# A change to a kernel

A Trainium2 kernel in Tile. Each change is traced through the code before it is run; then its result is given, and at the end why.

## The reference

~~~python
import numpy as np
import jax
import jax.numpy as jnp
def _softmax(x, axis=-1):
    return jax.nn.softmax(x, axis=axis)
def _gelu(x):
    return jax.nn.gelu(x, approximate=True)
def _silu(x):
    return jax.nn.silu(x)
def _sigmoid(x):
    return jax.nn.sigmoid(x)
def _layernorm(x, axis=-1, eps=1e-05):
    m = jnp.mean(x, axis=axis, keepdims=True)
    v = jnp.var(x, axis=axis, keepdims=True)
    return (x - m) / jnp.sqrt(v + eps)
def _scatter_add(tgt, idx, src, axis=0):
    return tgt.at[idx].add(src)
def _segment_sum(src, seg, n):
    return jax.ops.segment_sum(src, seg, n)
kernel_name = 'mk_xattn_seq_d1_seqx_r2_f32fa6'
def setup_inputs(seed: int=0):
    np.random.seed(seed)
    _w = jnp.asarray
    def _rec_inputs():
        import jax
        import jax.numpy as jnp
        _rk = jax.random.key(seed)
        x = -0.0001548 + 1 * jax.random.normal(jax.random.fold_in(_rk, 1), (2, 2048, 640), jnp.float32)
        _lenS = 2048 - jax.random.randint(jax.random.fold_in(_rk, 7), (2,), 0, max(1, 2048 // 4) + 1, jnp.int32)
        _lenS2 = 128 - jax.random.randint(jax.random.fold_in(_rk, 8), (2,), 0, max(1, 128 // 4) + 1, jnp.int32)
        _ctx_768P = jax.random.normal(jax.random.fold_in(_rk, 11), (2, 16, 384), jnp.float32)
        _ctx_768c = jax.random.dirichlet(jax.random.fold_in(_rk, 511), 0.3 * jnp.ones((16,), jnp.float32), (2, 128))
        _ctx_768t = jnp.einsum('bsk,bkd->bsd', _ctx_768c, _ctx_768P)
        _ctx_768t = _ctx_768t * jax.lax.rsqrt(jnp.mean(jnp.square(_ctx_768t)) + 1e-12) * 0.953939
        ctx_768 = 0.00141353 + 0.998943 * (_ctx_768t + 0.3 * jax.random.normal(jax.random.fold_in(_rk, 611), (2, 128, 384), jnp.float32))
        return (x, ctx_768)
    x, ctx_768 = _rec_inputs()
    def _L0_xattn_setup():
        import jax, jax.numpy as jnp
        import numpy as np
        HEADS = 8
        NUM_TOKENS = 4
        CROSS_ATTENTION_DIM = 384
        def _mha(q, k, v, heads=HEADS):
            B, Sq, H = q.shape
            Sk = k.shape[1]
            d = H // heads
            qh = q.reshape(B, Sq, heads, d).transpose(0, 2, 1, 3)
            kh = k.reshape(B, Sk, heads, d).transpose(0, 2, 1, 3)
            vh = v.reshape(B, Sk, heads, d).transpose(0, 2, 1, 3)
            scores = jnp.einsum('bhqd,bhkd->bhqk', qh, kh) * jnp.asarray(d, q.dtype) ** (-0.5)
            probs = jax.nn.softmax(scores, axis=-1)
            out = jnp.einsum('bhqk,bhkd->bhqd', probs, vh)
            return out.transpose(0, 2, 1, 3).reshape(B, Sq, H)
        key = jax.random.key(seed)
        ks = jax.random.split(key, 10)
        B, S, H, CAD, T = (4, 512, 640, CROSS_ATTENTION_DIM, NUM_TOKENS)
        sc = 0.02
        return {'hidden_states': jax.random.normal(ks[0], (B, S, H), jnp.float32), 'encoder_hidden_states': jax.random.normal(ks[1], (B, 77 + T, CAD), jnp.float32), 'Wq': jax.random.normal(ks[2], (H, H), jnp.float32) * sc, 'Wk': jax.random.normal(ks[3], (CAD, H), jnp.float32) * sc, 'Wv': jax.random.normal(ks[4], (CAD, H), jnp.float32) * sc, 'Wq_ca': jax.random.normal(ks[5], (T, H), jnp.float32) * sc, 'Wk_ca': jax.random.normal(ks[6], (CAD, H), jnp.float32) * sc, 'Wv_ca': jax.random.normal(ks[7], (CAD, H), jnp.float32) * sc, 'Wout': jax.random.normal(ks[8], (H, H), jnp.float32) * sc, 'b_out': jnp.zeros((H,), jnp.float32)}
    _L0_xattn_all = _L0_xattn_setup()
    _L0_xattn_in = {k: v for k, v in _L0_xattn_all.items() if k in ('Wq', 'Wk', 'Wv', 'Wq_ca', 'Wk_ca', 'Wv_ca', 'Wout', 'b_out')}
    del _L0_xattn_all
    return {'x': x, 'ctx_768': ctx_768, 'L0_xattn_Wq': _L0_xattn_in['Wq'], 'L0_xattn_Wk': _L0_xattn_in['Wk'], 'L0_xattn_Wv': _L0_xattn_in['Wv'], 'L0_xattn_Wq_ca': _L0_xattn_in['Wq_ca'], 'L0_xattn_Wk_ca': _L0_xattn_in['Wk_ca'], 'L0_xattn_Wv_ca': _L0_xattn_in['Wv_ca'], 'L0_xattn_Wout': _L0_xattn_in['Wout'], 'L0_xattn_b_out': _L0_xattn_in['b_out']}
def reference(x, ctx_768, L0_xattn_Wq, L0_xattn_Wk, L0_xattn_Wv, L0_xattn_Wq_ca, L0_xattn_Wk_ca, L0_xattn_Wv_ca, L0_xattn_Wout, L0_xattn_b_out):
    import jax
    import jax.numpy as jnp
    def _L0_xattn_ref(hidden_states, encoder_hidden_states, Wq, Wk, Wv, Wq_ca, Wk_ca, Wv_ca, Wout, b_out):
        import jax, jax.numpy as jnp
        import numpy as np
        HEADS = 8
        NUM_TOKENS = 4
        CROSS_ATTENTION_DIM = 384
        def _mha(q, k, v, heads=HEADS):
            B, Sq, H = q.shape
            Sk = k.shape[1]
            d = H // heads
            qh = q.reshape(B, Sq, heads, d).transpose(0, 2, 1, 3)
            kh = k.reshape(B, Sk, heads, d).transpose(0, 2, 1, 3)
            vh = v.reshape(B, Sk, heads, d).transpose(0, 2, 1, 3)
            scores = jnp.einsum('bhqd,bhkd->bhqk', qh, kh) * jnp.asarray(d, q.dtype) ** (-0.5)
            probs = jax.nn.softmax(scores, axis=-1)
            out = jnp.einsum('bhqk,bhkd->bhqd', probs, vh)
            return out.transpose(0, 2, 1, 3).reshape(B, Sq, H)
        residual = hidden_states
        unet_size = residual.shape[1]
        end_pos = encoder_hidden_states.shape[1] - NUM_TOKENS
        enc = encoder_hidden_states[:, :end_pos, :]
        ca = encoder_hidden_states[:, end_pos:, :]
        query = hidden_states @ Wq
        keyt = enc @ Wk
        valt = enc @ Wv
        hs = _mha(query, keyt, valt)
        ca_q1 = jnp.einsum('btc,th->bch', ca, Wq_ca)
        indices = np.linspace(0, CROSS_ATTENTION_DIM - 1, unet_size).astype(np.int64)
        ca_q1 = ca_q1[:, indices, :]
        ca_hs1 = _mha(ca_q1, residual, residual)
        ca_q2 = ca_hs1 @ Wq
        ca_k2 = ca @ Wk_ca
        ca_v2 = ca @ Wv_ca
        ca_hs2 = _mha(ca_q2, ca_k2, ca_v2)
        out = hs + ca_hs2
        out = out @ Wout + b_out
        out = out + residual
        return out
    x = _L0_xattn_ref(x, ctx_768, L0_xattn_Wq, L0_xattn_Wk, L0_xattn_Wv, L0_xattn_Wq_ca, L0_xattn_Wk_ca, L0_xattn_Wv_ca, L0_xattn_Wout, L0_xattn_b_out)
    return x
_drawn_inputs = setup_inputs
def setup_inputs(seed=0):
    import zlib
    import numpy as np
    out = dict(_drawn_inputs(seed))
    spreads = {'L0_xattn_b_out': (0.0, 0.1)}
    factors = {'L0_xattn_Wq': 7.813, 'L0_xattn_Wk': 7.767, 'L0_xattn_Wq_ca': 8.0, 'L0_xattn_Wk_ca': 8.0}
    for name, (base, spread) in spreads.items():
        noise = np.random.default_rng([zlib.crc32(name.encode()), seed]).standard_normal(out[name].shape)
        drawn = base * np.exp(spread * noise) if base else spread * noise
        out[name] = jnp.asarray(drawn.astype(out[name].dtype))
    for name, factor in factors.items():
        out[name] = (out[name] * factor).astype(out[name].dtype)
    return out
~~~

## The kernel

This version passes the check below. Parts that the changes do not touch are left out, as marked.

~~~python
from contextlib import ExitStack
import concourse.bass as bass
import concourse.tile as tile
from concourse import mybir
from concourse.masks import make_identity
from concourse._compat import with_exitstack
F32 = mybir.dt.float32
AF = mybir.ActivationFunctionType
ALU = mybir.AluOpType
AX = mybir.AxisListType
P = 128
HEADS = 8
T = 4
WITHIN = "within"
class TensorInOrder:
    def __init__(self, tc):
        self.tc, self.us = tc, 0.0
    def matmul(self, out, lhsT, rhs, **kw):
        ins = self.tc.nc.tensor.matmul(out, lhsT, rhs, **kw)
        self.tc.keep_in_program_order(ins)
        n = 1
        for size in rhs.shape[1:]:
            n *= size
        if min(lhsT.shape[0], lhsT.shape[1]) <= 32:
            self.us += (n / 1.2 + 97) / 2e3
        elif min(lhsT.shape[0], lhsT.shape[1]) <= 64:
            self.us += (n / 1.2 + 54) / 1e3
        else:
            self.us += 2 * max(n / 1.2, 109) / 1e3
    def transpose(self, out, in_, ident):
        ins = self.tc.nc.tensor.transpose(out, in_, ident)
        self.tc.keep_in_program_order(ins)
        self.us += 0.109
class Fill:
    def __init__(self, done, *parts):
        self.done, self.parts, self.open, self.us = done, list(parts), False, 0.0
    def add(self, *parts):
        self.parts += parts
    def blocked(self):
        return not self.parts or any(
            not w() if callable(w) else w not in self.done
            for w in getattr(self.parts[0], "needs", ())
        )
    def step(self, pe):
        if self.blocked():
            return False
        before = pe.us
        at = next(self.parts[0], self)
        self.us += pe.us - before
        self.open = at is WITHIN
        if at is self:
            self.parts.pop(0)
        return True
class Stage:
    def __init__(self, done, what, gen, *needs):
        self.done, self.what, self.gen, self.needs = done, what, gen, needs
    def __iter__(self):
        return self
    def __next__(self):
        self.needs = ()
        try:
            return next(self.gen)
        except StopIteration:
            self.done.add(self.what)
            raise
class Slots:
    def __init__(self, done, pool, number):
        self.done, self.pool = done, pool
        self.users = [set() for _ in range(number)]
    def free(self, n):
        return lambda: sum(u <= self.done for u in self.users) >= n
    def tile(self, shape, name, users):
        at = next(i for i, u in enumerate(self.users) if u <= self.done)
        self.users[at] = set(users)
        return self.pool.tile(shape, F32, tag=f"slot{at}", name=name)
class Mix:
    def __init__(self, pe, *fills):
        self.pe, self.fills, self.at = pe, [[f, w, f.us] for f, w in fills], None
    def step(self):
        if self.at is not None and self.at.open:
            return self.at.step(self.pe)
        for f, w, us in sorted(self.fills, key=lambda x: (x[0].us - x[2]) / x[1]):
            if f.step(self.pe):
                self.at = f
                return True
        return False
    def run(self, us=None):
        while us is None or us > 0:
            before = self.pe.us
            if not self.step():
                return 0.0
            if us is not None:
                us -= self.pe.us - before
        return us
    def until(self, done, what):
        while what not in done:
            for f, _, _ in self.fills:
                if any(getattr(p, "what", None) == what for p in f.parts):
                    while self.at is not None and self.at is not f and self.at.open:
                        self.at.step(self.pe)
                    self.at = f
                    if not f.step(self.pe):
                        assert what in done or self.step(), what
                    break
            else:
                assert what in done, what
@with_exitstack
def kernel_body(
# ... lines 109 to 121 left out
):
    nc = tc.nc
    pe = TensorInOrder(tc)
    B, S, H = x.shape
    NTOK, CAD = enc.shape[1], enc.shape[2]
    NK = NTOK - T
    D = H // HEADS
    NCH = H // P
    NCC = CAD // P
    NST = S // P
    NSB = S // 512
    HALF = H // 2
    SCALE = float(D) ** -0.5
    NUM, DEN = CAD - 1, S - 1
    T1 = T - 1
    Y = HEADS * T1
    D2 = 2 * D
    R = D2 - P
    G = 32
    ONE = Y + T
    const = ctx.enter_context(tc.tile_pool(name="const", bufs=1))
    xrow = ctx.enter_context(tc.tile_pool(name="xrow", bufs=3))
    xqp = ctx.enter_context(tc.tile_pool(name="xqp", bufs=1))
    hbm = ctx.enter_context(tc.tile_pool(name="hbm", bufs=2, space=bass.MemoryType.DRAM))
    done = set()
    slots = Slots(done, xqp, NSB + 1)
    ps_m = ctx.enter_context(tc.tile_pool(name="ps_m", bufs=3, space=bass.MemoryType.PSUM))
    ps_a = ctx.enter_context(tc.tile_pool(name="ps_a", bufs=1, space=bass.MemoryType.PSUM))
    matmul = pe.matmul
    transpose = pe.transpose
    ps_turns = [ps_m]
    ps_turn = [0]
    def mm_tile(name, pool=None):
        if pool is None:
            pool = ps_turns[ps_turn[0] % len(ps_turns)]
            ps_turn[0] += 1
        return pool.tile([P, 512], F32, tag="mm", name=name)
    on = ["A"]
    turn = [0]
    def evacuate(dst, src):
        turn[0] += 1
        if on[0][turn[0] % len(on[0])] == "A":
            nc.scalar.copy(dst, src)
        else:
            nc.vector.tensor_copy(dst, src)
    ident = const.tile([P, P], F32, name="ident")
    make_identity(nc, ident)
    def band(t, pattern, width, base=0):
        nc.gpsimd.memset(t, 1.0)
        nc.gpsimd.affine_select(
            out=t, in_=t, compare_op=ALU.is_ge, fill=0.0,
            base=base, pattern=pattern, channel_multiplier=1,
        )
        nc.gpsimd.affine_select(
            out=t, in_=t, compare_op=ALU.is_ge, fill=0.0,
            base=width - 1 - base, pattern=[[-a, n] for a, n in pattern], channel_multiplier=-1,
        )
    side = const.tile([P, 2], F32, name="side")
    band(side, [[-D, 2]], D)
    quarter = const.tile([P, 4], F32, name="quarter")
    band(quarter, [[-R, 4]], R)
    halves = const.tile([P, 2], F32, name="halves")
    nc.gpsimd.tensor_tensor(halves, quarter[:, :2], quarter[:, 2:], ALU.add)
    ones4 = const.tile([P, 4], F32, name="ones4")
    band(ones4, [[-G, 4]], 1, -ONE)
    ones = const.tile([P, 1], F32, name="ones")
    nc.vector.tensor_reduce(ones, ones4, AX.X, ALU.add)
    VH = 2 * R
    VR = D - VH
    side2 = const.tile([P, 2], F32, name="side2")
    band(side2, [[-VH, 2]], VH)
    eighth = const.tile([P, HEADS], F32, name="eighth")
    band(eighth, [[-VR, HEADS]], VR)
    s2f = const.tile([P, NCC, HEADS, T], F32, name="s2f")
    nc.gpsimd.memset(s2f, 0.0)
    wq_sb = const.tile([P, NCH, H], F32, name="wq_sb")
    wq4 = const.tile([P, NCH, P], F32, name="wq4")
    wout_sb = const.tile([P, NCH, H], F32, name="wout_sb")
    bias_sb = const.tile([P, H], F32, name="bias_sb")
    wyz = const.tile([P, B, 4, 2, G], F32, name="wyz")
    wyz4 = const.tile([P, B, 4, G], F32, name="wyz4")
    nc.gpsimd.memset(wyz, 0.0)
    nc.gpsimd.memset(wyz4, 0.0)
    kpad = const.tile([P, B, 3 * 4, NK], F32, name="kpad")
    vpad = [const.tile([P, HEADS, VH + 2 * VR], F32, name=f"vpad_{b}") for b in range(B)]
    y_sb = const.tile([P, NST, HEADS, G], F32, name="y_sb")
    w2_sb = const.tile([B * HEADS * T, H], F32, name="w2_sb")
    p2pad = const.tile([P, NCC, B, HEADS, T], F32, name="p2pad")
    cap = ctx.enter_context(tc.tile_pool(name="cap", bufs=1))
    small = ctx.enter_context(tc.tile_pool(name="small", bufs=3))
    sp_stack = ExitStack()
    sp = sp_stack.enter_context(tc.tile_pool(name="setup", bufs=1))
    STEPS = P * NUM // DEN + 1
    steps = sp.tile([P, NST, STEPS], F32, name="steps")
    nc.gpsimd.memset(steps, 1.0)
    first = sp.tile([P, NST], F32, name="first")
    for st in range(NST):
        q0 = st * P * NUM // DEN
        nc.vector.memset(first[:, st : st + 1], float(q0))
        nc.gpsimd.affine_select(
            out=steps[:, st], in_=steps[:, st], compare_op=ALU.is_ge, fill=0.0,
            base=NUM * P * st - DEN * (q0 + 1), pattern=[[-DEN, STEPS]], channel_multiplier=NUM,
        )
    counted = sp.tile([P, NST], F32, name="counted")
    nc.vector.tensor_reduce(counted, steps, AX.X, ALU.add)
    nc.vector.tensor_tensor(counted, counted, first, ALU.add)
    query = const.tile([P, NST], mybir.dt.uint32, name="query")
    nc.vector.tensor_copy(query, counted)
    ctx_sb = sp.tile([NTOK, B, CAD], F32, name="ctx_sb")
    nc.sync.dma_start(ctx_sb, enc.rearrange("b t c -> t b c"))
    wqca_sb = sp.tile([T, H], F32, name="wqca_sb")
    nc.sync.dma_start(wqca_sb, Wq_ca)
    def by_chunk(t):
        g = t.rearrange("p (c d) -> p c d", c=4)
        return g[:, :, :P], g[:, :, P:]
    def load_x(b, st, name):
        t = xrow.tile([P, H], F32, tag="x", name=f"{name}_{b}_{st}")
        nc.sync.dma_start(t, x[b, st * P : (st + 1) * P, :])
        return t
    def block_rows(name):
        return xrow.tile([P, 4 * H], F32, tag="xz", name=name, bufs=1)
    ca0 = const.tile([P, 2, CAD], F32, name="ca0")
    def load_ca(b):
        nc.gpsimd.memset(ca0, 0.0)
        for g in range(4):
            for u in range(2):
                row = G * g + Y
                nc.gpsimd.dma_start(ca0[row : row + T, u, :], enc[b, NK:, :])
    load_ca(0)
    def load_grouped(dst, w):
        nc.sync.dma_start(dst[:, :4, :], w.rearrange("(c r) n -> r c n", c=4)[:P])
        for g in range(4):
            nc.sync.dma_start(dst[R * g : R * (g + 1), 4, :], w[D2 * g + P : D2 * (g + 1), :])
    w_c = {}
    def load_w(name, w):
        w_c[name] = sp.tile([P, NCC, H], F32, tag="w", name=f"w_{name}", bufs=3)
        nc.sync.dma_start(w_c[name], w.rearrange("(c p) n -> p c n", p=P))
    rows_of = block_rows("xz").rearrange("p (k n) -> p k n", k=4)
    for st in range(4):
# ... lines 261 to 268 left out
    def columns(t, last):
        nc.vector.tensor_copy(
            last.rearrange("p n (g d) -> p n g d", g=4),
            t.rearrange("p n (g d) -> p n g d", g=4)[:, :, :, P:],
        )
        return lambda i, c: t[:, i, D2 * c : D2 * c + P] if c < 4 else last[:, i, :]
    ctxT = sp.tile([P, NCC, B, NTOK], F32, name="ctxT")
    caT = sp.tile([P, NCC, B * T], F32, name="caT")
    wqcaT = sp.tile([P, NCH, T], F32, name="wqcaT")
    def setup_first():
        for cc in range(NCC):
            pt = mm_tile(f"pt_ctx_{cc}")
            for b in range(B):
                transpose(
                    pt[:, b * NTOK : (b + 1) * NTOK], ctx_sb[:, b, cc * P : (cc + 1) * P], ident
                )
            evacuate(ctxT[:, cc, :, :].rearrange("p b t -> p (b t)"), pt[:, : B * NTOK])
        nc.vector.tensor_copy(
            caT.rearrange("p c (b t) -> p c b t", b=B), ctxT[:, :, :, NK:]
        )
        pw = mm_tile("pt_wqca")
        rest = sp.tile([T, P], F32, name="wqca_rest")
        nc.vector.tensor_copy(rest.rearrange("p (g d) -> p g d", g=4), by_chunk(wqca_sb)[1])
        for c in range(NCH):
            src = wqca_sb[:, D2 * c : D2 * c + P] if c < 4 else rest
            transpose(pw[:, c * T : (c + 1) * T], src, ident[:T, :T])
        nc.vector.tensor_copy(wqcaT.rearrange("p c t -> p (c t)"), pw[:, : NCH * T])
        spread_yz(wqcaT.rearrange("p (c x) t -> p c x t", x=1).to_broadcast([P, NCH, B, T]), Y)
    def spread_yz(w, k0):
        k1 = k0 + w.shape[3]
        for b in range(B):
            for j in range(2):
                nc.vector.tensor_scalar(
                    wyz[:, b, :, j, k0:k1], w[:, :4, b, :], side[:, j : j + 1], None, ALU.mult
                )
                nc.vector.tensor_scalar(
                    wyz4[:, b, 2 * j + 1, k0:k1], w[:, 4, b, :], halves[:, j : j + 1], None,
                    ALU.mult,
                )
    wq_of = columns(wq_sb, wq4)
    def setup_a2():
        mask = sp.tile([P, NCH, HEADS], F32, tag="mask", name="mask")
        nc.gpsimd.memset(mask, 0.0)
        for c in range(4):
            nc.gpsimd.tensor_copy(mask[:, c, 2 * c : 2 * c + 2], side)
        nc.gpsimd.tensor_copy(mask[:, 4, :].rearrange("p (g j) -> p g j", j=2)[:, :, 1], quarter)
        kca_of = columns(w_c["kca"], sp.tile([P, NCC, P], F32, tag="w4", name="kca4"))
        p2 = mm_tile("p2_kca")
        for c in range(NCH):
            for cc in range(NCC):
                matmul(
                    p2[:, c * B * T : (c + 1) * B * T],
                    kca_of(cc, c),
                    caT[:, cc, :],
                    start=(cc == 0),
                    stop=(cc == NCC - 1),
                )
        yield 4.0
        load_w("vca", Wv_ca)
        flat = sp.tile([P, NCH, B, T], F32, name="flat_kca")
        nc.vector.tensor_copy(flat.rearrange("p c b t -> p (c b t)"), p2[:, : NCH * B * T])
        diff = sp.tile([P, NCH, B, T1], F32, name="diff_kca")
        nc.vector.tensor_tensor(
            diff, flat[:, :, :, 1:], flat[:, :, :, :1].to_broadcast([P, NCH, B, T1]), ALU.subtract
        )
        blk = sp.tile([P, NCH, B, HEADS, T1], F32, tag="blk", name="blk_kca")
        for b in range(B):
            nc.vector.tensor_tensor(
                blk[:, :, b, :, :],
                diff[:, :, b, :].unsqueeze(2).to_broadcast([P, NCH, HEADS, T1]),
                mask.unsqueeze(3).to_broadcast([P, NCH, HEADS, T1]),
                ALU.mult,
            )
        pa = mm_tile("pa2", ps_a)
        for i in range(NCH):
            wqT = sp.tile([P, NCH, P], F32, tag="wqT", name=f"wqT_{i}", bufs=2)
            for c0, c1 in ((0, 4), (4, NCH)):
                pt = mm_tile(f"pt_wq_{i}_{c0}")
                for c in range(c0, c1):
                    transpose(
                        pt[:, (c - c0) * P : (c - c0 + 1) * P],
                        wq_of(i, c),
                        ident,
                    )
                evacuate(
                    wqT[:, c0:c1, :].rearrange("p c s -> p (c s)"), pt[:, : (c1 - c0) * P]
                )
            yield 1.5
            for c in range(NCH):
                matmul(
                    pa[:, i * B * Y : (i + 1) * B * Y],
                    wqT[:, c, :],
                    blk[:, c, :, :, :].rearrange("p b h t -> p (b h t)"),
                    start=(c == 0),
                    stop=(c == NCH - 1),
                )
            yield 1.5
        spread_yz(pa[:, : NCH * B * Y].rearrange("p (i b k) -> p i b k", i=NCH, b=B), 0)
    def setup_keys():
        load_w("v", Wv)
        k_of = columns(w_c["k"], sp.tile([P, NCC, P], F32, tag="w4", name="k4"))
        for c in range(NCH):
# ... lines 371 to 379 left out
            pk3 = pk[:, : B * NTOK].rearrange("p (b t) -> p b t", b=B)[:, :, :NK]
            for i in range(2 if c < 4 else 4):
                of = side[:, i : i + 1] if c < 4 else quarter[:, i : i + 1]
                nc.vector.tensor_scalar(kpad[:, :, 2 * c + i, :], pk3, of, None, ALU.mult)
            yield
    def setup_values():
# ... lines 386 to 393 left out
        vca = sp.tile([B * T, NCH * P], F32, name="vca")
        def spread(dst, src, u):
            s4 = src.rearrange("p (h d) -> p h d", h=4)
            d4 = dst[:, 4 * u : 4 * u + 4, :]
            evacuate(d4[:, :, :VH], s4[:, :, :VH])
            for j in range(2):
                evacuate(
                    d4.rearrange("p (g j) d -> p g j d", j=2)[
                        :, :, j, VH + VR * j : VH + VR * (j + 1)
                    ],
                    s4.rearrange("p (g j) d -> p g j d", j=2)[:, :, j, VH:],
                )
# ... lines 406 to 431 left out
        vcaT = sp.tile([P, NCH, B, T], F32, name="vcaT")
        evacuate(vcaT.rearrange("p c b t -> p (c b t)"), pt[:, : NCH * B * T])
        mask = sp.tile([P, NCH, HEADS], F32, tag="mask", name="mask_v")
# ... lines 435 to 438 left out
        blk = sp.tile([P, NCH, B, HEADS, T], F32, tag="blk", name="blk_vca")
# ... lines 440 to 461 left out
        for u in range(2):
# ... lines 463 to 466 left out
                    blk[:, c, :, :, :].rearrange("p b h t -> p (b h t)"),
                    wout_sb[:, c, u * HALF : (u + 1) * HALF],
                    start=(c == 0), stop=(c == NCH - 1),
                )
            evacuate(w2_sb[:, u * HALF : (u + 1) * HALF], pw[: B * HEADS * T, :HALF])
            yield
    late = ExitStack()
    pools = {}
    def open_late():
        for name, bufs in (("ea", 2), ("prod", 1), ("e", 2), ("ht", 5), ("eb", 1), ("pT", 1)):
            pools[name] = late.enter_context(tc.tile_pool(name=f"p_{name}", bufs=bufs))
    xt = {}
    blocks = [(b, sb) for b in range(B) for sb in range(NSB)]
    yz_of, o2_of, q_of, e_of, pT_of, early_of = {}, {}, {}, {}, {}, {}
    def x_tile(b, sb):
        users = [("yz", b, sb)] if (b, sb) not in xt else []
        users += [("q", b, sb)] if b == 0 or not users else []
        xt[b, sb] = slots.tile([P, 4, NCH, P], f"xt_{b}_{sb}", users)
        return xt[b, sb]
    def x_first():
        t = x_tile(0, 0)
        flat = t.rearrange("p k c s -> p (k c s)")
        for n in range(4 * NCH):
            k, c = divmod(n, NCH)
            if n % 4 == 0:
                pt = mm_tile(f"pt_x_{n // 4}")
            transpose(
                pt[:, n % 4 * P : (n % 4 + 1) * P], rows_of[:, k, c * P : (c + 1) * P], ident
            )
            if n % 4 == 3:
                evacuate(flat[:, (n - 3) * P : (n + 1) * P], pt)
    def x_block(b, sb):
        t = x_tile(b, sb)
        xi = block_rows(f"xi_{b}_{sb}")
        most = xi[:, : 4 * 4 * P].rearrange("p (c r a) -> p c r a", c=4, a=R)
        rest = xi[:, 4 * 4 * P :].rearrange("p (r a) -> p r a", a=R)
        v = x[b, 512 * sb : 512 * (sb + 1), :].rearrange("(r s) (c d) -> s c r d", s=R, c=4)
        for i in range(4):
            rows = slice(R * i, R * (i + 1))
            nc.sync.dma_start(most[rows], v[:, :, :, R * i : R * (i + 1)])
            nc.sync.dma_start(rest[rows], v[:, i, :, P:])
        for k in range(4):
            nc.vector.transpose(
                t[:, k, :4], most[:, :, 4 * k : 4 * (k + 1)].rearrange("p c r a -> p c (r a)")
            )
        nc.vector.transpose(t[:, :, 4], rest.rearrange("p (k r) a -> p k (r a)", k=4))
        yield
    def yz_block(b, sb):
        t = xt[b, sb]
        yz = yz_of[b, sb] = cap.tile([P, 2, 512], F32, tag="yz", name=f"yz_{b}_{sb}", bufs=NSB + 1)
        ps = [mm_tile(f"pyz_{b}_{sb}_{u}") for u in range(2)]
        for c in range(4):
            half = slice(2 * G * (c % 2), 2 * G * (c % 2 + 1))
            matmul(
                ps[c // 2][half, :], wyz[:, b, c, :, :].rearrange("p j k -> p (j k)"), t[:, :, c, :],
                start=True, stop=False, skip_group_check=True,
            )
        for u in range(2):
            half = slice(2 * R * u, 2 * R * (u + 1))
            matmul(
                ps[u], wyz4[half, b, :, :].rearrange("p g k -> p (g k)"), t[half, :, 4, :],
                start=False, stop=True, skip_group_check=True,
            )
        for u in range(2):
            nc.scalar.activation(yz[:, u, :], ps[u], AF.Identity, bias=ones)
        yield
        for u in range(2):
            py = mm_tile(f"pt_y_{b}_{sb}_{u}")
            for k in range(4):
                transpose(py[:, k * P : (k + 1) * P], yz[:, u, k * P : (k + 1) * P], ident)
            evacuate(
                y_sb[:, 4 * sb : 4 * sb + 4, 4 * u : 4 * u + 4, :].rearrange("p s g k -> p s (g k)"),
                py.rearrange("p (s k) -> p s k", s=4),
            )
            yield
    def maxima(b, sq, mx, sb, gap):
        yz = yz_of[b, sb]
        for ct in range(NCC):
            for u in range(2):
                q4 = sq.tile([P, 4, 512], F32, tag="sq", name=f"s1_{b}_{sb}_{ct}_{u}")
                for g in range(4):
                    matmul(
                        q4[:, g, :],
                        ca0[G * g : G * (g + 1), u, ct * P : (ct + 1) * P],
                        yz[G * g : G * (g + 1), u, :],
                        start=True,
                        stop=True,
                    )
                nc.vector.tensor_reduce(mx[:, ct, u, :, sb], q4, AX.X, ALU.max)
                yield gap
                if (ct, u) == (1, 0):
                    done.add(("half", b, sb))
    def less_maxima(b, mx):
        mt = pools["ea"].tile([P, NCC, 2, P], F32, tag="ea", name=f"mt_{b}")
        nc.gpsimd.memset(mt, 0.0)
        mt_cols = mt.rearrange("p a j (g k) -> p (a j) g k", k=32)[:, :, :, ONE]
        nc.vector.tensor_reduce(mt_cols, mx.rearrange("p a j g s -> p (a j) g s"), AX.X, ALU.max)
        yield 1.0
        for j in range(2):
            pm = mm_tile(f"pm_{b}_{j}")
            for ct in range(NCC):
                transpose(pm[:, ct * P : (ct + 1) * P], mt[:, ct, j, :], ident)
            nc.vector.tensor_tensor(ca0[:, j, :], ca0[:, j, :], pm[:, :CAD], ALU.subtract)
        yield 1.0
    def contraction(b, sq, gap):
        prod = pools["prod"].tile([P, NCC, 2, 4, Y], F32, tag="prod", name=f"prod_{b}")
        for j in range(2):
            acc = mm_tile(f"acc_{b}_{j}", ps_a)
            def contract(st, e):
                for g in range(4):
                    matmul(
                        acc[32 * g : 32 * (g + 1), :CAD],
                        y_sb[:, st, 4 * j + g, :],
                        e[:, g, :],
                        start=(st == 0),
                        stop=(st == NST - 1),
                    )
            last = None
            for st in range(NST):
                q4 = sq.tile([P, 4, 512], F32, tag="sq", name=f"s2_{b}_{j}_{st}")
                for g in range(4):
                    matmul(
                        q4[:, g, :CAD],
                        yz_of[b, st // 4][G * g : G * (g + 1), j, st % 4 * P : (st % 4 + 1) * P],
                        ca0[G * g : G * (g + 1), j, :],
                        start=True,
                        stop=True,
                    )
                e = pools["ea"].tile([P, 4, CAD], F32, tag="ea", name=f"ea_{b}_{j}_{st}")
                nc.scalar.activation(e, q4[:, :, :CAD], AF.Exp, scale=SCALE)
                if last is not None:
                    contract(st - 1, last)
                last = e
                yield gap
            contract(NST - 1, last)
            accs = pools["ea"].tile([P, 4, CAD], F32, tag="ea", name=f"accs_{b}_{j}")[:, 0, :]
# ... lines 603 to 608 left out
            r = small.tile([P, NCC, 4], F32, tag="r1", name=f"r1_{b}_{j}")
# ... lines 610 to 617 left out
        for ct in range(NCC):
            nc.vector.tensor_reduce(
                s2f[:, ct, :, 1:],
                prod[:, ct, :, :, :].rearrange("p j g (h t) -> p h t (j g)", t=T1),
                AX.X, ALU.add,
            )
        N = NCC * HEADS
        s2 = s2f.rearrange("p a h t -> p (a h) t")
        m2 = small.tile([P, N], F32, tag="m2", name=f"m2_{b}", bufs=1)
        nc.vector.tensor_reduce(m2, s2, AX.X, ALU.max)
        p2 = small.tile([P, N, T], F32, tag="p2", name=f"p2_{b}", bufs=1)
        nc.vector.tensor_tensor(p2, s2, m2.unsqueeze(2).to_broadcast([P, N, T]), ALU.subtract)
        nc.scalar.activation(p2, p2, AF.Exp, scale=SCALE)
        r2 = small.tile([P, N], F32, tag="r2", name=f"r2_{b}", bufs=1)
        nc.vector.tensor_reduce(r2, p2, AX.X, ALU.add)
        nc.vector.reciprocal(r2, r2)
        nc.gpsimd.memset(p2pad, 0.0)
# ... lines 635 to 646 left out
        p2T = pools["ea"].tile([P, 4, CAD], F32, tag="ea", name=f"p2T_{b}")[: B * HEADS * T, 0, :]
        nc.scalar.copy(p2T, pt[: B * HEADS * T, :CAD])
        yield 1.5
        o2_of[b] = hbm.tile([CAD, H], F32, tag=f"o2_{b}", name=f"o2_{b}", bufs=1)
        for ct in range(NCC):
            o2 = xrow.tile([P, H], F32, tag="x", name=f"o2_{b}_{ct}")
            for u in range(2):
                cols = slice(u * HALF, (u + 1) * HALF)
                po = mm_tile(f"po2_{b}_{ct}_{u}")
                matmul(
                    po[:, :HALF], p2T[:, ct * P : (ct + 1) * P], w2_sb[:, cols],
                    start=True, stop=True,
                )
                nc.vector.tensor_tensor(o2[:, cols], po[:, :HALF], bias_sb[:, cols], ALU.add)
            nc.sync.dma_start(o2_of[b][ct * P : (ct + 1) * P, :], o2)
            yield 1.5
        done.add(("o2", b))
    def queries(n, chunks):
        t = xt[blocks[n]]
        if chunks[0] == 0:
            q_of[n] = slots.tile([P, NCH, 512], f"q_{n}", [("s", 2 * n), ("s", 2 * n + 1)])
        for c in chunks:
            pq = mm_tile(f"pq_{n}_{c}")
            for i in range(NCH):
                matmul(
                    pq, wq_of(i, c), t[:, :, i, :],
                    start=(i == 0), stop=(i == NCH - 1),
                )
                if i < NCH - 1:
                    yield WITHIN
            evacuate(q_of[n][:, c, :], pq)
            yield
    def tiles(m):
        b, m = divmod(m, NST // 2)
        return [(b, 2 * m + k) for k in range(2)]
    def scores(m):
        q = q_of[m // 2]
        for b, st in tiles(m):
            rows = slice(st % 4 * P, (st % 4 + 1) * P)
            e = pools["e"].tile([P, HEADS, NTOK], F32, tag="e", name=f"p_{b}_{st}")
            for u in range(2):
                sc = mm_tile(f"sc_{b}_{st}_{u}")
                for i, c in enumerate((2 * u, 2 * u + 1, 4)):
                    to = sc[:, : 4 * NK].rearrange("p (i j k) -> p i j k", i=2, j=2)
                    n0 = 2 * c if c < 4 else 2 * (4 + u)
                    matmul(
                        to[:, i, :, :] if c < 4 else to[:, :, 1, :],
                        q[:, c, rows],
                        kpad[:, b, n0 : n0 + 2, :],
                        start=(i == 0),
                        stop=(i == 2),
                        skip_group_check=True,
                    )
                s4 = sc[:, : 4 * NK].rearrange("p (h k) -> p h k", k=NK)
                m = small.tile([P, 4], F32, tag="m", name=f"m_{b}_{st}_{u}")
                nc.vector.tensor_reduce(m, s4, AX.X, ALU.max)
                nc.vector.tensor_tensor(
                    e[:, 4 * u : 4 * u + 4, :NK], s4,
                    m.unsqueeze(2).to_broadcast([P, 4, NK]), ALU.subtract,
                )
                if u == 0:
                    yield
            et = e[:, :, :NK]
            nc.scalar.activation(et, et, AF.Exp, scale=SCALE)
            nc.gpsimd.memset(e[:, :, NK:], 0.0)
            r = small.tile([P, HEADS], F32, tag="r", name=f"r_{b}_{st}")
            nc.vector.tensor_reduce(r, et, AX.X, ALU.add)
            nc.vector.reciprocal(r, r)
            nc.gpsimd.tensor_tensor(et, et, r.unsqueeze(2).to_broadcast([P, HEADS, NK]), ALU.mult)
            e_of[b, st] = e
            yield
    def turned(m):
        eb = pools["eb"].tile([P, 4, 2, HEADS, R], F32, tag="eb", name=f"eb_{m}")
        for k, at in enumerate(tiles(m)):
            nc.vector.transpose(eb[:, :, k], e_of.pop(at).rearrange("p h (j b) -> p j h b", j=4))
        kept = hbm.tile([P, 4, 2 * HEADS * R], F32, tag="hbm", name=f"kept_{m}")
        nc.sync.dma_start(kept, eb.rearrange("p j k h a -> p j (k h a)"))
        pT = pT_of[m] = pools["pT"].tile([P, 4, 2, HEADS, R], F32, tag="pT", name=f"pT_{m}")
        by_keys = kept.rearrange("(i b) j n -> j b i n", i=4)
        for j in range(4):
            nc.sync.dma_start(
                pT[R * j : R * (j + 1)].rearrange("p i k h a -> p i (k h a)"), by_keys[j]
            )
        yield
    def values(m):
        N = 2 * P
        b = tiles(m)[0][0]
        xr = [load_x(b, tiles(m)[0][1], "xo")]
        pT = pT_of.pop(m)
        hsT = []
        for c0, n in ((0, 2), (2, 2), (4, 1)):
            ph = mm_tile(f"ph_{m}_{c0}")
            for k in range(n):
                for h in (2 * (c0 + k), 2 * (c0 + k) + 1) if c0 < 4 else ():
                    half = slice(VH * (h % 2), VH * (h % 2 + 1))
                    matmul(
                        ph[half, k * N : (k + 1) * N], vpad[b][:, h, :VH], pT[:, :, :, h, :].rearrange("p i k a -> p k i a"),
                        start=True, stop=True, skip_group_check=True,
                    )
            for h in (0, 2, 4, 6, 1, 3, 5, 7) if c0 == 4 else ():
                quarter = slice(R * (h // 2), R * (h // 2 + 1))
                matmul(
                    ph[quarter, :N], vpad[b][:, h, VH:], pT[:, :, :, h, :].rearrange("p i k a -> p k i a"),
                    start=(h % 2 == 0), stop=(h % 2 == 1), skip_group_check=True,
                )
            t = pools["ht"].tile([P, n * N], F32, tag=f"ht{n}", name=f"hsT_{m}_{c0}", bufs=2)
            evacuate(t, ph[:, : n * N])
            hsT += [t[:, k * N : (k + 1) * N] for k in range(n)]
            yield
        for k, (b, st) in enumerate(tiles(m)):
            rows = slice(k * P, (k + 1) * P)
            if k == 0:
                xr.append(load_x(b, st + 1, "xo"))
            whole = ("o2", b) in done
            if whole:
                add_second(xr[k], b, st)
            for u in range(2):
                cols = slice(u * HALF, (u + 1) * HALF)
                po = mm_tile(f"po_{b}_{st}_{u}")
                for c in range(NCH):
                    matmul(
                        po[:, :HALF], hsT[c][:, rows], wout_sb[:, c, cols],
                        start=(c == 0), stop=(c == NCH - 1),
                    )
                    if c == 2:
                        yield WITHIN
                nc.vector.tensor_tensor(xr[k][:, cols], xr[k][:, cols], po[:, :HALF], ALU.add)
                yield
            if whole:
                nc.sync.dma_start(out[b, st * P : (st + 1) * P, :], xr[k])
            else:
                early_of[b, st] = hbm.tile([P, H], F32, tag="early", name=f"early_{b}_{st}", bufs=8)
                nc.sync.dma_start(early_of[b, st], xr[k])
    def add_second(t, b, st):
        nc.gpsimd.indirect_dma_start(
            out=t, out_offset=None, in_=o2_of[b],
            in_offset=bass.IndirectOffsetOnAxis(ap=query[:, st : st + 1], axis=0),
            compute_op=ALU.add,
        )
    def completed(b, st):
        t = xrow.tile([P, H], F32, tag="x", name=f"xe_{b}_{st}")
        nc.sync.dma_start(t, early_of.pop((b, st)))
        add_second(t, b, st)
        nc.sync.dma_start(out[b, st * P : (st + 1) * P, :], t)
        yield
    def stage(what, gen, *needs):
        return Stage(done, what, gen, *needs)
    def pair(first, second):
        live = [first, second]
        while live:
            for g in list(live):
                at = WITHIN
                while at is WITHIN:
                    at = next(g, live)
                    if at is live:
                        live.remove(g)
                    else:
                        yield at
    def chain(*parts):
        for p in parts:
            yield from p
    def weave(main, fill):
        due = 0.0
        for gap in main:
            due = fill.run(due + gap)
    mx_of = {}
    sq_stack = ExitStack()
    sq = sq_stack.enter_context(tc.tile_pool(name="ps_sq", bufs=1, space=bass.MemoryType.PSUM))
    units = B * NST // 2
    def begin(b):
        mx_of[b] = small.tile([P, NCC, 2, 4, NSB], F32, tag="mx", name=f"mx_{b}", bufs=1)
    def ahead(m):
        parts, needs = [], []
        if m + 1 < units:
            parts.append(turned(m + 1))
        if m + 2 < units:
            parts.append(stage(("s", m + 2), scores(m + 2)))
        n = m // 2 + 2
        if NSB <= n < len(blocks):
            if m % 2 == 0:
                parts.append(queries(n, (0, 1, 2)))
                needs += [("again", *blocks[n]), slots.free(1)]
            else:
                parts.append(stage(("q", *blocks[n]), queries(n, (3, 4))))
        return stage(("t", m), pair(chain(*parts), values(m)), *needs)
    setup_first()
    begin(0)
    x_first()
    def adapter_stages(kind, b, sb, *needs):
        gen = x_block(b, sb) if kind == "x" else yz_block(b, sb)
        return stage((kind, b, sb), gen, *needs)
    def early(n):
        needs = [("x", *blocks[n])] if n else []
        return stage(("q", *blocks[n]), queries(n, range(NCH)), slots.free(1), *needs)
    own = Fill(
        done,
        adapter_stages("x", 0, 1),
        stage("keys", setup_keys()),
        adapter_stages("yz", 0, 1, ("half", 0, 0)),
        adapter_stages("x", 0, 2),
        stage("values", setup_values()),
        adapter_stages("yz", 0, 2, ("half", 0, 1)),
        adapter_stages("x", 0, 3),
        adapter_stages("yz", 0, 3, ("half", 0, 2)),
    )
    text = Fill(done, early(0), early(1), early(2))
    Mix(pe, (text, 1)).run(5.0)
    fill = Mix(pe, (own, 1), (text, 1))
    weave(setup_a2(), fill)
    own.parts.insert(0, adapter_stages("yz", 0, 0))
    for sb in range(NSB):
        fill.until(done, ("yz", 0, sb))
        weave(maxima(0, sq, mx_of[0], sb, 3.0), fill)
    fill.until(done, "values")
    sp_stack.close()
    open_late()
    text.add(
        early(3), stage(("s", 0), scores(0)), stage("turned", turned(0)),
        stage(("s", 1), scores(1)), *[ahead(m) for m in range(units)],
    )
    weave(less_maxima(0, mx_of[0]), fill)
    ps_turns[:] = [ps_m]
    on[0] = "D"
    own.add(adapter_stages("x", 1, 0, slots.free(1), ("q", *blocks[NSB - 1])))
    weave(contraction(0, sq, 2.0), fill)
    begin(1)
    on[0] = "A"
    ps_turns[:] = [ps_m, ps_m, ps_m, ps_a]
    own.add(adapter_stages("yz", 1, 0), *[stage("early", completed(*at)) for at in early_of])
    for sb in range(1, NSB):
        own.add(
            adapter_stages("x", 1, sb, slots.free(1)),
            adapter_stages("yz", 1, sb, ("half", 1, sb - 1)),
        )
    own.add(*[stage(("again", 1, sb), x_block(1, sb), slots.free(2)) for sb in range(NSB)])
    fill = Mix(pe, (own, 1), (text, 1))
    for sb in range(NSB):
        fill.until(done, ("yz", 1, sb))
        weave(maxima(1, sq, mx_of[1], sb, 4.8), fill)
    weave(less_maxima(1, mx_of[1]), fill)
    ps_turns[:] = [ps_m]
    on[0] = "AD"
    weave(contraction(1, sq, 2.0), fill)
    own.add(*[stage("early", completed(*at)) for at in early_of])
    sq_stack.close()
    ps_rest = ctx.enter_context(tc.tile_pool(name="ps_r", bufs=4, space=bass.MemoryType.PSUM))
    ps_turns[:] = [ps_m, ps_m, ps_m, ps_a, ps_rest, ps_rest, ps_rest, ps_rest]
    fill.run()
    assert not own.parts and not text.parts
    late.close()
_INS = [
    "x", "ctx_768", "L0_xattn_Wq", "L0_xattn_Wk", "L0_xattn_Wv", "L0_xattn_Wq_ca",
    "L0_xattn_Wk_ca", "L0_xattn_Wv_ca", "L0_xattn_Wout", "L0_xattn_b_out",
]
_OUTS = [((2, 2048, 640), "float32")]
def kernel(**inputs):
    import numpy as _np
    import concourse.bacc as _bacc
    import concourse.tile as _tile
    from concourse import mybir as _mybir
    from concourse.bass_utils import run_bass_kernel_spmd as _run
    nc = _bacc.Bacc("TRN2", target_bir_lowering=False, num_devices=1)
    arrays, args = {}, []
    for name in _INS:
        a = _np.ascontiguousarray(inputs[name])
        arrays[f"in_{name}_dram"] = a
        args.append(nc.dram_tensor(f"in_{name}_dram", a.shape, _mybir.dt.from_np(a.dtype), kind="ExternalInput").ap())
    for i, (shape, dtype) in enumerate(_OUTS):
        dt = _mybir.dt.from_np(_np.dtype(dtype))
        args.append(nc.dram_tensor(f"out_{i}_dram", shape, dt, kind="ExternalOutput").ap())
    with _tile.TileContext(nc) as tc:
        kernel_body(tc, *args)
    r = _run(nc, [arrays], core_ids=[0])
    got = tuple(r.results[0][f"out_{i}_dram"] for i in range(len(_OUTS)))
    return got[0]
~~~

## The check

Each version is built for the chip and then run in the instruction-level simulator with its race detector on. The run must end, and the outputs must be finite and agree with the reference within bounds. A version can fail by a data race, a semaphore race, a deadlock, NaN or inf, wrong values, a read of memory that it has not written, or a refusal by the build. The simulator fills memory that was never written with NaN and refuses most reads of bytes that still belong to an earlier tile. Tile gives a tile its slot at its first write; tiles of one tag take their slots in the order in which the code first writes them, while other ready work may be reordered; a deadlock over slots is found when the kernel is built. The race detector takes semaphore waits and drains, with what follows from them, as order. Queue order serves between TensorE's matmuls and transposes, except in the row-tile case below; on another engine it does not order a compute instruction's write after an earlier compute instruction's read, whatever the distance. It also counts as data races, when nothing orders them, two engines on one PSUM bank and 32-partition quadrant, reads included; two matmuls from different row tiles of one tiling mode into one bank and quadrant; and two Pool instructions in which different Q7 cores both read or both write the same 16 partitions, the cores being counted from each operand's start partition. A wait on an engine's compute instruction covers its earlier compute instructions. Most reads of SBUF or PSUM bytes last written under another tensor's name are refused, padding included.

## Change 1, to the kernel above

~~~diff
--- before.py
+++ after.py
@@ -478,13 +478,15 @@
     xt = {}
     blocks = [(b, sb) for b in range(B) for sb in range(NSB)]
     yz_of, o2_of, q_of, e_of, pT_of, early_of = {}, {}, {}, {}, {}, {}
-    def x_tile(b, sb):
-        users = [("yz", b, sb)] if (b, sb) not in xt else []
-        users += [("q", b, sb)] if b == 0 or not users else []
-        xt[b, sb] = slots.tile([P, 4, NCH, P], f"xt_{b}_{sb}", users)
-        return xt[b, sb]
+    def x_tile(b, sb, again):
+        users = [] if again else [("yz", b, sb)]
+        users += [("q", b, sb)] if again or b == 0 else []
+        t = slots.tile([P, 4, NCH, P], f"xt_{b}_{sb}", users)
+        for kind in ("q",) if again else ("q", "yz") if b == 0 else ("yz",):
+            xt[kind, b, sb] = t
+        return t
     def x_first():
-        t = x_tile(0, 0)
+        t = x_tile(0, 0, False)
         flat = t.rearrange("p k c s -> p (k c s)")
         for n in range(4 * NCH):
             k, c = divmod(n, NCH)
@@ -495,8 +497,8 @@
             )
             if n % 4 == 3:
                 evacuate(flat[:, (n - 3) * P : (n + 1) * P], pt)
-    def x_block(b, sb):
-        t = x_tile(b, sb)
+    def x_block(b, sb, again=False):
+        t = x_tile(b, sb, again)
         xi = block_rows(f"xi_{b}_{sb}")
         most = xi[:, : 4 * 4 * P].rearrange("p (c r a) -> p c r a", c=4, a=R)
         rest = xi[:, 4 * 4 * P :].rearrange("p (r a) -> p r a", a=R)
@@ -512,7 +514,7 @@
         nc.vector.transpose(t[:, :, 4], rest.rearrange("p (k r) a -> p k (r a)", k=4))
         yield
     def yz_block(b, sb):
-        t = xt[b, sb]
+        t = xt["yz", b, sb]
         yz = yz_of[b, sb] = cap.tile([P, 2, 512], F32, tag="yz", name=f"yz_{b}_{sb}", bufs=NSB + 1)
         ps = [mm_tile(f"pyz_{b}_{sb}_{u}") for u in range(2)]
         for c in range(4):
@@ -661,10 +663,13 @@
             nc.sync.dma_start(o2_of[b][ct * P : (ct + 1) * P, :], o2)
             yield 1.5
         done.add(("o2", b))
+    def room(n):
+        q_of[n] = slots.tile([P, NCH, 512], f"q_{n}", [("s", 2 * n), ("s", 2 * n + 1)])
+        yield from ()
     def queries(n, chunks):
-        t = xt[blocks[n]]
-        if chunks[0] == 0:
-            q_of[n] = slots.tile([P, NCH, 512], f"q_{n}", [("s", 2 * n), ("s", 2 * n + 1)])
+        t = xt["q", *blocks[n]]
+        if n not in q_of:
+            yield from room(n)
         for c in chunks:
             pq = mm_tile(f"pq_{n}_{c}")
             for i in range(NCH):
@@ -824,12 +829,14 @@
         n = m // 2 + 2
         if NSB <= n < len(blocks):
             if m % 2 == 0:
+                parts.insert(0, room(n))
                 parts.append(queries(n, (0, 1, 2)))
                 needs += [("again", *blocks[n]), slots.free(1)]
             else:
                 parts.append(stage(("q", *blocks[n]), queries(n, (3, 4))))
         return stage(("t", m), pair(chain(*parts), values(m)), *needs)
     setup_first()
+    print(round(pe.us,1), 'begin(0)', [len(f[0].parts) for f in fill.fills] if 'fill' in dir() and hasattr(fill,'fills') else '', max([d[1] for d in done if d[0]=='t' and isinstance(d[1],int)] or [-1]))
     begin(0)
     x_first()
     def adapter_stages(kind, b, sb, *needs):
@@ -849,26 +856,32 @@
         adapter_stages("x", 0, 3),
         adapter_stages("yz", 0, 3, ("half", 0, 2)),
     )
-    text = Fill(done, early(0), early(1), early(2))
+    text = Fill(done, *[early(n) for n in range(NSB)])
     Mix(pe, (text, 1)).run(5.0)
     fill = Mix(pe, (own, 1), (text, 1))
+    print(round(pe.us,1), 'weave(setup_a2(), fill)', [len(f[0].parts) for f in fill.fills] if 'fill' in dir() and hasattr(fill,'fills') else '', max([d[1] for d in done if d[0]=='t' and isinstance(d[1],int)] or [-1]))
     weave(setup_a2(), fill)
     own.parts.insert(0, adapter_stages("yz", 0, 0))
     for sb in range(NSB):
         fill.until(done, ("yz", 0, sb))
+        print(round(pe.us,1), 'weave(maxima(0, sq, mx_of[0], sb, 3.0), fill)', [len(f[0].parts) for f in fill.fills] if 'fill' in dir() and hasattr(fill,'fills') else '', max([d[1] for d in done if d[0]=='t' and isinstance(d[1],int)] or [-1]))
         weave(maxima(0, sq, mx_of[0], sb, 3.0), fill)
+    print(round(pe.us,1), 'fill.until(done, "values")', [len(f[0].parts) for f in fill.fills] if 'fill' in dir() and hasattr(fill,'fills') else '', max([d[1] for d in done if d[0]=='t' and isinstance(d[1],int)] or [-1]))
     fill.until(done, "values")
     sp_stack.close()
     open_late()
     text.add(
-        early(3), stage(("s", 0), scores(0)), stage("turned", turned(0)),
-        stage(("s", 1), scores(1)), *[ahead(m) for m in range(units)],
+        stage(("s", 0), scores(0)), stage("turned", turned(0)), stage(("s", 1), scores(1)),
+        *[ahead(m) for m in range(units)],
     )
+    print(round(pe.us,1), 'weave(less_maxima(0, mx_of[0]), fill)', [len(f[0].parts) for f in fill.fills] if 'fill' in dir() and hasattr(fill,'fills') else '', max([d[1] for d in done if d[0]=='t' and isinstance(d[1],int)] or [-1]))
     weave(less_maxima(0, mx_of[0]), fill)
     ps_turns[:] = [ps_m]
     on[0] = "D"
     own.add(adapter_stages("x", 1, 0, slots.free(1), ("q", *blocks[NSB - 1])))
+    print(round(pe.us,1), 'weave(contraction(0, sq, 2.0), fill)', [len(f[0].parts) for f in fill.fills] if 'fill' in dir() and hasattr(fill,'fills') else '', max([d[1] for d in done if d[0]=='t' and isinstance(d[1],int)] or [-1]))
     weave(contraction(0, sq, 2.0), fill)
+    print(round(pe.us,1), 'begin(1)', [len(f[0].parts) for f in fill.fills] if 'fill' in dir() and hasattr(fill,'fills') else '', max([d[1] for d in done if d[0]=='t' and isinstance(d[1],int)] or [-1]))
     begin(1)
     on[0] = "A"
     ps_turns[:] = [ps_m, ps_m, ps_m, ps_a]
@@ -878,21 +891,27 @@
             adapter_stages("x", 1, sb, slots.free(1)),
             adapter_stages("yz", 1, sb, ("half", 1, sb - 1)),
         )
-    own.add(*[stage(("again", 1, sb), x_block(1, sb), slots.free(2)) for sb in range(NSB)])
-    fill = Mix(pe, (own, 1), (text, 1))
+    again = Fill(done, *[stage(("again", 1, sb), x_block(1, sb, True), slots.free(2)) for sb in range(NSB)])
+    fill = Mix(pe, (own, 1), (text, 1), (again, 1))
     for sb in range(NSB):
         fill.until(done, ("yz", 1, sb))
+        print(round(pe.us,1), 'weave(maxima(1, sq, mx_of[1], sb, 4.8), fill)', [len(f[0].parts) for f in fill.fills] if 'fill' in dir() and hasattr(fill,'fills') else '', max([d[1] for d in done if d[0]=='t' and isinstance(d[1],int)] or [-1]))
         weave(maxima(1, sq, mx_of[1], sb, 4.8), fill)
+    print(round(pe.us,1), 'weave(less_maxima(1, mx_of[1]), fill)', [len(f[0].parts) for f in fill.fills] if 'fill' in dir() and hasattr(fill,'fills') else '', max([d[1] for d in done if d[0]=='t' and isinstance(d[1],int)] or [-1]))
     weave(less_maxima(1, mx_of[1]), fill)
     ps_turns[:] = [ps_m]
     on[0] = "AD"
+    print(round(pe.us,1), 'weave(contraction(1, sq, 2.0), fill)', [len(f[0].parts) for f in fill.fills] if 'fill' in dir() and hasattr(fill,'fills') else '', max([d[1] for d in done if d[0]=='t' and isinstance(d[1],int)] or [-1]))
     weave(contraction(1, sq, 2.0), fill)
     own.add(*[stage("early", completed(*at)) for at in early_of])
+    print(round(pe.us,1), 'sq_stack.close()', [len(f[0].parts) for f in fill.fills] if 'fill' in dir() and hasattr(fill,'fills') else '', max([d[1] for d in done if d[0]=='t' and isinstance(d[1],int)] or [-1]))
     sq_stack.close()
     ps_rest = ctx.enter_context(tc.tile_pool(name="ps_r", bufs=4, space=bass.MemoryType.PSUM))
     ps_turns[:] = [ps_m, ps_m, ps_m, ps_a, ps_rest, ps_rest, ps_rest, ps_rest]
+    print(round(pe.us,1), 'fill.run()', [len(f[0].parts) for f in fill.fills] if 'fill' in dir() and hasattr(fill,'fills') else '', max([d[1] for d in done if d[0]=='t' and isinstance(d[1],int)] or [-1]))
     fill.run()
-    assert not own.parts and not text.parts
+    assert not own.parts and not text.parts and not again.parts
+    print(round(pe.us,1), 'late.close()', [len(f[0].parts) for f in fill.fills] if 'fill' in dir() and hasattr(fill,'fills') else '', max([d[1] for d in done if d[0]=='t' and isinstance(d[1],int)] or [-1]))
     late.close()
 _INS = [
     "x", "ctx_768", "L0_xattn_Wq", "L0_xattn_Wk", "L0_xattn_Wv", "L0_xattn_Wq_ca",
~~~

### Trace

1. The hunks in order.
- `x_tile(b, sb, again)`: keys `xt` by kind ("q" or "yz") and derives the slot users from `again`.
- `x_first`, `x_block`: pass the flag.
- `yz_block`: reads `xt["yz", b, sb]`.
- `room(n)`: takes the q slot; `queries` calls it only if `n not in q_of`, and reads `xt["q", *blocks[n]]`.
- `ahead`: puts `room(n)` first in its chain.
- `text`: starts with all four `early(n)`; the later `text.add` loses `early(3)`.
- `again`: a third `Fill` in the last `Mix`, no longer the tail of `own`.
- Prints, and an assert that includes `again`.
No instruction, PSUM shape or pool is added; emission order and slot choice change.

2. Do the prints fail? Before the first one `fill` is an unbound local, so `dir()` lacks it and the conditional gives `''`. Later `fill.fills` holds `[f, w, us]` lists, so `f[0].parts` exists. `done` also holds strings: "turned" has `d[0]=='t'`, but `isinstance("u", int)` is false. "keys", "values" and "early" fail the first test. The `or [-1]` covers an empty list. `xt["q", *blocks[n]]` needs a Python that takes a star in a subscript; nothing printed says otherwise, and this stays a small residue.

3. Who writes each `xt` key before its read? `x_tile(0, sb, False)` sets both kinds. `x_tile(1, sb, False)` sets "yz" only, and `x_tile(1, sb, True)` sets "q" only. `yz_block(1, sb)` follows its x stage in `own`, a FIFO. `queries(4..7)` read "q" behind `("again", *blocks[n])` in `needs`. `early(0)` follows `x_first`; `early(1..3)` need `("x", *blocks[n])`. If an again block were issued ahead of the first x block of the same sb, the keys remain apart. Users: batch 0 holds yz and q, batch 1 first holds yz, again holds q. Each matches the tile's readers.

4. Slots in batch 0: five of 10 KiB (NSB=4). `adapter_stages("x", 0, sb)` has no `free` need, so can `next(i ...)` find nothing now that `early(3)` is early?
- x01: at most x00 and q0 are held.
- x02: `own` has passed yz01, so the worst is x00 (until q0 ends), q0, x01, or q0, x01, q1. Two are free.
- x03: yz02 is done. If q0 is not finished: x00, q0, x01, x02, four held. If q1 is unfinished: q0, q1, x01, x02, four. If q2 is unfinished: q0, q1, q2, x02, four. x03 fits as the fifth.
- `early(3)` needs x03 complete and a slot: q0, q1, q2, x03 plus q3 makes five.
The former order also held q0 to q3 before `scores(0)`, so there is no further demand. Then q3 done frees x03 and leaves one slot for x10.

5. `room` against its need: `Stage.__next__` clears `needs` and in the same call enters `pair`, whose first `next` runs `room` to its end (`yield from ()`) before `turned`. The slot tested free is the slot taken. Between `room` and the first `evacuate` into q, users `("s", 2n)` and `("s", 2n+1)` keep others off the tag, so first writes keep code order. `scores(2n)` comes in `ahead(2n-2)`, after `queries` in `ahead(2n-4)` and `ahead(2n-3)` complete.

6. Can the three fills lock each other over slots in batch 1? Again takes one only when two are free, so it leaves one. Worst at m=4: s0..s5 are done, q3 is held, a0, a1, a2 are held, one free.
- `own` takes it for x(1,sb): yz(1,sb) needs `("half", 1, sb-1)`, which the preceding maxima already gave when `until` asks, so it frees again; at most four such x stages exist, and afterwards `text` gets the slot.
- `text` takes it for q4: x is blocked, `until` falls to `self.step()`, and m=4 and m=5 need nothing else. They finish s6, s7 and q(1,0), freeing q3 and a0.
- m=6: q4, a1, a2, a3 held, q5 is the fifth; m=7 finishes s9 and q(1,1), freeing q4 and a1.
The last blocks, m=8 and m=10, go the same way. The final `fill.run()` can empty all three.

7. Does the earlier again let more than eight `early` tiles be live at once? In batch 0, `ahead(4)` needs again(1,0), which enters the mix only after `contraction(0)`, so at most m=0..3 write early tiles: eight. Those already in `early_of` when `own.add` lists it are completed in `own` before x11 and yz11, which `until` forces.
In batch 1, if all of batch 0's are completed, a ninth would need m=12 before `("o2", 1)`. By `pe.us`: scores 12 × 0.413 = 5.0, values about 14.0, queries about 10.7 per unit. Reaching the end of m=11 costs about 10 + 4×19 + 8×29.7, roughly 324. The gaps are about 70 to 75 for `contraction(0)` (part unseen), 24 × 4.8 = 115 for maxima, and again about 75, so roughly 265. m=12 is not reached, with real margin.

8. PSUM: may a half-filled tile be stranded in `ps_a` when `acc` asks for it? At a `WITHIN` inside `ahead`, `pair` stays with the same generator (`while at is WITHIN`), so pq and po are finished and evacuated before it turns to the other one. The `early` queries yield `WITHIN` to the mix too, and those run while `ps_turns` is `[ps_m]`. An open `early` pq holds one of three `ps_m` buffers; `less_maxima` takes two pm tiles. `until` drains an open fill before changing it. TensorE instructions stay in program order by `keep_in_program_order`, and banks still belong to one live tile each.

9. `block_rows` has tag "xz" with one buffer, shared by own and again x blocks. Each `x_block` emits all DMAs and transposes before its only `yield`, so two never interleave, and the second's first DMA waits for the release after the first's `nc.vector.transpose`. `early(3)` touches only const, slot and PSUM tiles, none from the closed `setup` pool. The DMA rule in the Trainium skill's "DMA: Bandwidth & Descriptors", that completion and not queue order is what orders dependent transfers, is met by the tile dependencies, which are unchanged in kind.

10. Could an again block sit behind `pT` on the sync queue and close a cycle? pT(m+1) waits for `values(m)`; the consumer of again(n) is `queries(n)` in a stage that starts only after that again has been emitted, and `values` of the preceding stage ends before it. Its PE instructions therefore follow the matmuls that release pT.

11. No certain fault appears. The numbers of every matmul are as before. The riskiest new access is q's slot taken ahead of its write, closed by `parts.insert(0, room(n))` together with `slots.free(1)`. The remaining doubt is a slot cycle in the reordered schedule that unseen lines could reveal. The forecast is a pass.

Verdict before the run: it passes the check (chance of passing: 82 in 100).

### Result

The version produced NaN or inf.

~~~text
output 0 (2, 2048, 640): relative error nan (under 2e-2 is asked for); farthest at (1, 256, 0): nan for 0.14409330487251282; 81920 of 2621440 elements are not finite
~~~

## Trying a fix

The message's 81920 elements are 128 × 640, one row tile; (1, 256, 0) begins `st = 2` of batch 1, the `k == 0` tile of `values(9)`. `values` reads `whole` before the projection, then yields, and enters `early_of` only afterwards. If `contraction(1)` ends in between, `own.add(...)` lists `early_of` without (1, 2). The final `fill.run()` then stores that tile to `early`, no `completed` follows, and `out` keeps NaN; (1, 3) reads `whole` true. The separate `again` Fill and the moved `early(3)` shifted the pace into this window. One repair is to let no tile enter `early_of` after `("o2", b)` is done. Testing again at the store covers both batches' lists.

~~~diff
--- before.py
+++ after.py
@@ -778,4 +778,7 @@
                 nc.vector.tensor_tensor(xr[k][:, cols], xr[k][:, cols], po[:, :HALF], ALU.add)
                 yield
+            if not whole and ("o2", b) in done:
+                add_second(xr[k], b, st)
+                whole = True
             if whole:
                 nc.sync.dma_start(out[b, st * P : (st + 1) * P, :], xr[k])
~~~

`done.add(("o2", b))` is the last statement of `contraction`, and no fill step runs between it and the list of `early_of`. A straddling tile now takes its second part directly and is stored to `out`. The new risk is tag "x": the tile stays live until `o2` reaches DRAM. At most two `xr` tiles are held, leaving one of three buffers for the `o2` tiles, so a slot deadlock is unlikely. A wrong value hidden by the NaN is a smaller doubt. Chance of passing: 91 in 100.

The patched version passed the check.

The run confirms that the patched version passes, though it was not run on a chip; it does not show which part of change 1 moved the emission order, so naming the `again` Fill and `early(3)` above was an inference. The patch cures the fault and keeps change 1 whole. It gives up early release for a straddling tile, whose tag "x" buffer now stays live until `o2` is in DRAM. The closing assert could also require an empty `early_of`.

## Why change 1 failed

A flag sampled before a `yield` must be read again where the work list depends on it, or the list must take in every such entry, however late it is made; here the last list is built only once, at the end of `contraction(1)`. This rule comes from the code. The passing kernel has the same window; only its emission order, in which no tile of batch 1 straddled the end of `contraction(1)`, protected it. A tile of batch 0 that straddled `contraction(0)` would still be in `early_of` for the second list. A chip would be harmed too: by the code, no instruction writes those output rows.

The trace in hindsight. Step 7 was too narrow. Its conclusion that "m=12 is not reached" is not what failed; it asked only whether more than eight `early` tiles are live at once, and did not ask whether every tile sent to `early_of` gets a `completed`. Its own figures pointed to the gap: 10 + 4×19 + 5×29.7 is about 235 after unit 8, and about 264 after unit 9, against an end of the contraction near 265. That is rough, but it puts the list beside unit 9.

Step 8 noted that `pair` stays with one generator through `WITHIN`, so pq and po are whole when it turns to the other, but not that the output tile `xr[k]` is left half done by the plain `yield`. Step 11's reason, "The numbers of every matmul are as before", cannot cover a tile whose final store is never emitted. Step 1 was too narrow as well: it held that only emission order and slot choice change, but through `whole` the emission order also decides which stores and adds are emitted at all.

To carry over. When a change shifts how generators interleave, check each flag read before a `yield` and used after it against any work list built once in between: here, `whole` against the snapshot of `early_of`.
